# A change to a kernel

A Trainium2 kernel in raw Bass. Each change is traced through the code before it is run; then its result is given, and at the end why.

## The inputs

From the reference program:

~~~python
kernel_name = 'mk_gnn_resnorm_d2_gnn_r8_a703b8'
~~~

The reference program's inputs, by name, type and shape:

~~~text
x: float32 [6250, 160]
src: int32 [200000]
dst: int32 [200000]
edge_attr_16: float32 [200000, 16]
edge_attr_32: float32 [200000, 32]
edge_attr_4: float32 [200000, 4]
node_vec1: float32 [6250, 1]
L0_gnn_W1: float32 [64, 8, 64]
L0_gnn_W2: float32 [32, 8, 64]
L0_gnn_W3: float32 [64, 8, 32]
L0_gnn_W4: float32 [32, 8, 32]
L0_gnn_Wm: float32 [160, 160]
L0_gnn_bm: float32 [160]
L0_gnn_Wu: float32 [320, 160]
L0_gnn_bu: float32 [160]
L1_gnn_Wfc1: float32 [16, 64]
L1_gnn_Wfc2: float32 [64, 192]
L1_gnn_Wsc0: float32 [64, 64]
L1_gnn_Wsc1: float32 [32, 32]
L1_gnn_Wl1_0: float32 [64, 64]
L1_gnn_Wl1_1: float32 [32, 32]
L1_gnn_Wl2_s: float32 [96, 64]
L1_gnn_Wl2_v: float32 [96, 32]
L1_gnn_Wa: float32 [96, 1]
~~~

## The kernel

This version passes the check below. Parts that the changes do not touch are left out, as marked.

~~~python
import concourse.bass as bass
from concourse import mybir
from contextlib import ExitStack
import numpy as np
fp32 = mybir.dt.float32
bf16 = mybir.dt.bfloat16
i32 = mybir.dt.int32
ALU = mybir.AluOpType
ACT = mybir.ActivationFunctionType
AX = mybir.AxisListType
P = 128
N_NODES = 6250
# ... lines 13 to 26 left out
EP = 16
# ... lines 28 to 35 left out
MSG = 162
# ... lines 37 to 41 left out
QUAD = 4
# ... lines 43 to 62 left out
def alloc_rank(ctx, nc, g, banks, counts_only, stage="", beside=None):
    R = Rank()
    def sb(n, s, d=fp32):
        return ctx.enter_context(nc.sbuf_tensor(f"{stage}{g.name}_{n}", s, d))
    def sem(n):
        return nc.alloc_semaphore(name=f"{stage}{g.name}_{n}")
# ... lines 69 to 80 left out
    R.ones = sb("ones", [P, row])
# ... lines 82 to 99 left out
    R.s_counted = sem("counted")
# ... lines 101 to 129 left out
        last = nc.vector.tensor_tensor(
            tile[:, par, :, :], R.digits[:, d, bass.ds(step * GROUPS, GROUPS)].unsqueeze(2).broadcast_to([P, GROUPS, size]),
            C["iota"][:, 0:size].unsqueeze(1).broadcast_to([P, GROUPS, size]), ALU.is_equal)
# ... lines 133 to 138 left out
        last = nc.tensor.matmul(R.ps_h[:, q, :, :], hi, lo, start=start and q == 0, stop=stop and q == Q - 1)
# ... lines 140 to 397 left out
CHUNK = 2 * GROUPS
CHUNKS = TILES // CHUNK
class Scatter:
    def __init__(self, ctx, nc, s_begun, name, width):
        self.name, self.width = name, width
        self.stage = ctx.enter_context(nc.sbuf_tensor(f"{name}_stage", [P, 2, CHUNK, width], fp32))
# ... lines 404 to 409 left out
    for dram, at in parts:
# ... lines 411 to 425 left out
        at = bass.ds(c * CHUNK, CHUNK)
# ... lines 427 to 442 left out
def load_rank_constants(nc, ctx, sem, A, ident, ident16, iota, first, stage=""):
    G0, G1 = A["groupings"]
    def sb(n, s, d=fp32):
        return ctx.enter_context(nc.sbuf_tensor(stage + n, s, d))
# ... lines 447 to 458 left out
    consts += [(ident, A["ident"]), (iota, A["iota"])] if first else [(not_earlier32, A["not_earlier"]), (tile_end, A["tile_end"])]
# ... lines 460 to 474 left out
def gnn_kernel(nc, A, out, scratch):
    D0 = 160
    NS, NV = 64, 32
# ... lines 478 to 488 left out
    with outer:
        def sb_in(ctx, stage=""):
            return lambda n, s, d=fp32: ctx.enter_context(nc.sbuf_tensor(stage + n, s, d))
        def ps_in(ctx, stage=""):
            return lambda n, s, d=fp32: ctx.enter_context(nc.psum_tensor(stage + n, s, d))
        def sem_in(ctx, stage=""):
            return lambda n: ctx.enter_context(nc.semaphore(stage + n))
        sb = sb_in(outer)
# ... lines 497 to 500 left out
        ident = sb("ident", [P, P])
# ... lines 502 to 515 left out
        W1_ = D0 + 1
        def edges_out_of_order(engine):
            return engine.value_load(out_of_order[0:1, 0:1], min_val=0, max_val=4 * SLOTS)
        with nc.cleanup_on_exit(), ExitStack() as ctx:
            sb, ps = sb_in(ctx), ps_in(ctx)
            def sem(n):
                return nc.alloc_semaphore(name=n)
# ... lines 523 to 532 left out
            with ExitStack() as pro:
# ... lines 534 to 552 left out
                before = sb("before", [P, P])
# ... lines 554 to 580 left out
                with nc.Block() as block:
# ... lines 582 to 737 left out
                    def _(pe):
# ... lines 739 to 764 left out
                        nc.tensor.matmul(ps_n[:, 64 + SRC_BUCKETS:64 + 2 * SRC_BUCKETS], before[:, :], small[:, 0, :], start=True, stop=True).then_inc(s_sums_ps, 1)
# ... lines 766 to 784 left out
            with ExitStack() as main:
# ... lines 786 to 793 left out
                by_node = sb("by_node", [P, 2, D0, 32])
# ... lines 795 to 802 left out
                stage = sb("stage", [P, 2, EP, MSG])
                place = sb("place", [P, 2, EP], i32)
                ps_y = [ps(f"ps_y{b}", [P, 512]) for b in range(3)]
                ps_m = [ps(f"ps_m{b}", [P, 512]) for b in range(4)]
                ps_at = ps("ps_at", [P, 512])
                s_w, s_set = sem("w"), sem("set")
# ... lines 809 to 812 left out
                s_at, s_sel, s_xt_ps, s_y, s_ev = sem("at"), sem("sel"), sem("xt_ps"), sem("y"), sem("ev")
# ... lines 814 to 820 left out
                spare = [by_node[0:1, r, :, :].rearrange("o c w -> o (c w)")[:, QUAD * QUAD_EDGES:] for r in range(2)]
# ... lines 822 to 835 left out
                S_, X_, Y_, Z_ = slice(NV, NV + NS), slice(0, NV), slice(NV + NS, P), slice(P, D0)
                BZ, BS, BX, BY = (slice(8 * b, 8 * b + 8) for b in range(4))
                with nc.Block() as block:
                    @block.sync
                    def _(sp):
# ... lines 841 to 851 left out
                        for tile, dram in ((w_xy[0:64, 0:512], W1), (w_xy[0:64, 512:768], W3), (w_xy[64:96, 0:512], W2), (w_xy[64:96, 512:768], W4),
                                           (w_xy[96:128, 0:512], W2), (w_xy[96:128, 512:768], W4), (w_z[:, 0:512], W2), (w_z[:, 512:768], W4)):
                            sp.dma_start(tile, dram).then_inc(s_w, 16)
                        sp.dma_start(quarter[:, :], A["quarter"]).then_inc(s_set, 16)
                        sp.dma_start(node_no[:, :], A["node_no"]).then_inc(s_set, 16)
                        sp.dma_start(row_no[:, :], A["row_no"]).then_inc(s_set, 16)
                        sp.dma_start(pad_place[:, :], A["pad_place"]).then_inc(s_set, 16)
# ... lines 859 to 870 left out
                            sp.wait_ge(s_free, EPOCHS * 2)
                            sp.dma_start(to[:, 0:QB, :], flat[0:QB * P * QUAD_EDGES].rearrange("(b p e) -> p b e", p=P, e=QUAD_EDGES)).then_inc(s_in, 16)
                            sp.dma_start(to[0:QR, QB, :], flat[QB * P * QUAD_EDGES:].rearrange("(p e) -> p e", e=QUAD_EDGES)).then_inc(s_in, 16)
# ... lines 874 to 881 stand in the diff
                                pool.wait_ge(s_out[r], t * (16 * EP))
                                pool.sem_inc(s_begun, 1)
                            pool.wait_ge(s_place, n + 1)
                            pool.wait_ge(s_loc, n + 1)
                            for g in range(PAIRS0):
                                pool.wait_ge(s_mev, n * PAIRS0 + (BANKS + g + 1))
                                pool.sem_inc(s_begun, 1)
                                for k in (2 * g, 2 * g + 1):
                                    nc.gpsimd.indirect_dma_start(out=msgs, out_offset=bass.IndirectOffsetOnAxis(ap=place[:, r, k:k + 1], axis=0),
                                                                 in_=stage[:, r, k, :], in_offset=None).then_inc(s_out[r], 16)
# ... lines 892 to 900 left out
                    def _(dve):
                        dve.wait_ge(s_set, 96)
# ... lines 903 to 909 left out
                        def places(t, at, key, fresh, s, lo, hi):
                            def find(i):
                                if i >= 2:
                                    dve.wait_ge(s_took, t * UNITS + (i - 1))
                                elif at is not None:
# ... lines 915 to 917 left out
                            def count(i):
# ... lines 919 to 922 left out
                                elif at is not None:
# ... lines 924 to 931 left out
                            cols = slice(SPANC, 2 * SPANC) if at is None else bass.ds(at, SPANC)
                            if fresh and lo == 0:
                                if at is not None:
# ... lines 935 to 968 left out
                        def products(t, r):
                            n = t * 2 + r
                            for c, ready in ((S_, 8), (X_, YEV), (slice(NV + NS, D0), YEV)):
                                dve.wait_ge(s_ev, n * YEV + ready)
                                nc.vector.transpose(by_attr[:, r, :, c, :].rearrange("p k c h -> p c k h"), by_node[:, r, c, :]).then_inc(s_attr, 1)
# ... lines 974 to 1047 left out
                    def _(act):
# ... lines 1049 to 1052 left out
                        def keep(r, bank, at, size, c, b, factor):
                            nc.scalar.activation(by_node[:, r, c, b], bank[:, at:at + size].rearrange("p (b c) -> p c b", b=8), ACT.Copy, scale=factor).then_inc(s_ev, 1)
# ... lines 1055 to 1072 left out
                        def message(n, r, g):
                            act.wait_ge(s_msg, n * PAIRS0 + (PAIRS0 + g + 1))
                            nc.scalar.copy(stage[:, r, 2 * g:2 * g + 2, 0:D0], ps_m[g % BANKS][:, 0:2 * D0].rearrange("p (k c) -> p k c", k=2)).then_inc(s_mev, 1)
                        def epoch(t, r, counted, first=False, last=False):
# ... lines 1077 to 1079 left out
                            nc.scalar.copy(stage[:, r, :, D0 + 1], loc[:, bass.ds(n * EP, EP)]).then_inc(s_loc, 1)
                            if counted is not None:
                                act.wait_ge(s_kept, counted)
# ... lines 1083 to 1099 left out
                        act.wait_ge(s_set, 96)
# ... lines 1101 to 1115 left out
                        for c, table in enumerate((src_q, dst_q)):
                            for b in range(QB + 1):
                                rows = P if b < QB else QR
                                act.wait_ge(s_quad_ps, c * (QB + 1) + b + 1)
                                nc.scalar.copy(table[:, b * P:b * P + rows, :].rearrange("p j v -> p v j"),
                                               ps_m[b][:, :].rearrange("p (v j) -> p v j", v=QUAD)[:, :, 0:rows]).then_inc(s_tabs, 1)
                    @block.tensor
                    def _(pe):
# ... lines 1124 to 1130 left out
                        def product(bank, at, rows, cols, source, weights):
                            return nc.tensor.matmul(bank[:, at:at + cols.stop - cols.start], source[rows, :], weights[rows, cols], start=True, stop=True,
                                                    tile_position=(rows.start, 0))
# ... lines 1134 to 1212 left out
            def sem(n):
                return nc.alloc_semaphore(name=n)
# ... lines 1215 to 1314 left out
            def sem(n):
                return nc.alloc_semaphore(name="any_" + n)
# ... lines 1317 to 1357 left out
        with nc.cleanup_on_exit(), ExitStack() as ctx:
            sb, ps = sb_in(ctx, "z_"), ps_in(ctx, "z_")
            def sem(n):
                return nc.alloc_semaphore(name="z_" + n)
            RING = 2 * GPB0
            CX, CS, CY, CZ = 0, NV, NV + NS, P
# ... lines 1364 to 1379 left out
            onehot = sb("onehot", [P, 2, BATCH0, 8])
# ... lines 1381 to 1385 left out
            ones = sb("ones", [P, 1])
# ... lines 1387 to 1391 left out
            s_zero, s_w, s_prep, s_dve = (sem(n) for n in ("zero", "w", "prep", "dve"))
# ... lines 1393 to 1640 left out
        with ExitStack() as ctx:
# ... lines 1642 to 1670 left out
            ps_f = [ps(f"ps_f{r}", [P, 512]) for r in range(2)]
            ps_s = [ps(f"ps_s{r}", [P, 512]) for r in range(2)]
            WEIGHTS = 16 * 17
            s_zero, s_scaled, s_wc_ps, s_wc = (sem(n) for n in ("zero", "scaled", "wc_ps", "wc"))
# ... lines 1675 to 1680 left out
            s_f, s_fo, s_bo = sem("f"), sem("fo"), sem("bo")
            s_st = [sem(f"st{r}") for r in range(2)]
            s_w = sem("w")
            with nc.Block() as block:
                @block.sync
                def _(sp):
                    sp.wait_ge(s_zero, 2)
# ... lines 1688 to 1695 left out
                    for tile, dram in pieces:
                        sp.dma_start(tile, dram).then_inc(s_w, 16)
# ... lines 1698 to 1702 left out
                    def store(t, r):
                        i = t * 2 + r
                        at = bass.ds(i * P, P)
                        sp.wait_ge(s_fo, i + 1)
# ... lines 1707 to 1726 left out
                def _(pool):
                    nc.gpsimd.memset(wn_a[:, :], 0.0).then_inc(s_zero, 1)
                    nc.gpsimd.memset(wn_b[:, :], 0.0).then_inc(s_zero, 1)
# ... lines 1730 to 1740 left out
                def _(dve):
                    nc.vector.memset(eps[:, :], 1e-5)
                    dve.wait_ge(s_w, WEIGHTS)
                    nc.vector.tensor_scalar(wn_a[:, :], wn_a[:, :], factor1[:, 0:1], None, ALU.mult).then_inc(s_scaled, 1)
                    nc.vector.tensor_scalar(wn_b[:, :], wn_b[:, :], factor1[:, 1:2], None, ALU.mult).then_inc(s_scaled, 1)
# ... lines 1746 to 1748 left out
                    def update(t, r):
# ... lines 1750 to 1757 left out
                        dve.wait_ge(s_w, WEIGHTS)
                        dve.wait_ge(s_bn, i + 1)
                        nc.vector.bn_aggr(mean_var[:, r, :], stats[:, r, :]).then_inc(s_var, 1)
                    def normalise(j, r):
                        dve.wait_ge(s_std, j + 1)
                        nc.vector.reciprocal(rstd[:, r, :], std[:, r, :]).then_inc(s_rstd, 1)
                        dve.wait_ge(s_rstd, j + 1)
                        nc.vector.tensor_scalar(x1[:, r, :], y[:, r, :], mean_var[:, r, 0:1], rstd[:, r, :], ALU.subtract, ALU.mult).then_inc(s_x1, 1)
# ... lines 1766 to 1791 left out
                def _(act):
                    def deviation(i, r):
                        act.wait_ge(s_var, i + 1)
                        nc.scalar.activation(std[:, r, :], mean_var[:, r, 1:2], ACT.Sqrt, bias=eps[:, :]).then_inc(s_std, 1)
# ... lines 1796 to 1798 left out
                    def products(t, r, first):
# ... lines 1800 to 1803 left out
                        nc.scalar.activation(f_out[:, r, :], ps_f[r][:, 0:D0], ACT.Copy, scale=vec[:, bass.ds(j, 1)]).then_inc(s_fo, 1)
# ... lines 1805 to 1824 left out
                def _(pe):
                    pe.wait_ge(s_w, WEIGHTS)
# ... lines 1827 to 1831 left out
                    pe.wait_ge(s_scaled, 2)
# ... lines 1833 to 1842 left out
                    def transposes(j, r, first):
# ... lines 1844 to 1847 left out
                        nc.tensor.transpose(ps_t[r][:, P:2 * P], x1[:, r, NV:D0], ident[:, :]).then_inc(s_t, 1)
                    def products(j, r, first):
                        if not first:
                            pe.wait_ge(s_fo, j - 1)
                            pe.wait_ge(s_bo, j - 1)
                        pe.wait_ge(s_x1t, j + 1)
                        for bank, c in ((ps_f[r], 0), (ps_s[r], D0)):
# ... lines 1855 to 1877 left out
        with ExitStack() as ctx:
            sb, ps, sem = sb_in(ctx, "q_"), ps_in(ctx, "q_"), sem_in(ctx, "q_")
            AHEAD, BATCH = 4, 2 * QUAD
# ... lines 1881 to 1884 left out
            CX, CY, CZ, C0, CB0, CBZ = range(6)
            OUT = D0 + 2
# ... lines 1887 to 1889 left out
            wl2 = sb("wl2", [P, 6, OUT])
# ... lines 1891 to 1893 left out
            counted = sb("counted", [P, 3], bf16)
            zero = sb("zero", [P, 1])
            a16 = sb("a16", [P, AHEAD, 2, QUAD * 16])
            a4 = sb("a4", [P, AHEAD, 2, QUAD * 4])
            index = sb("index", [P, AHEAD, BATCH], i32)
            fg = sb("fg", [P, RING, QUAD, D0])
            onehot = sb("onehot", [P, AHEAD, BATCH, 32], bf16)
            onehot_sh = sb("onehot_sh", [P, AHEAD, BATCH, 4, 32])
            scal_t = sb("scal_t", [P, P])
            hidden = sb("hidden", [P, 2, PAIRS, P])
            prod = sb("prod", [P, 2, BATCH, 2, D0])
            sums = sb("sums", [P, SLOTS_E + 1, W1_])
            full = sb("full", [P, 4, W1_])
            ta = sb("ta", [P, 4, 4, 32])
            tb = sb("tb", [P, 4, 4, 32])
            base = sb("base", [P, D0])
            gate = sb("gate", [P, 4])
            y = sb("y", [P, D0])
            stats = sb("stats", [P, 6])
            mean_var = sb("mean_var", [P, 2])
            std = sb("std", [P, 1])
            rstd = sb("rstd", [P, 1])
            x2 = sb("x2", [P, D0])
            ps_t = ps("ps_t", [P, 512])
            ps_h = ps("ps_h", [P, PAIRS, P])
            ps_w = ps("ps_w", [P, 2, 2, 2, 256])
            ps_m = ps("ps_m", [P, 512])
            ps_f = ps("ps_f", [P, 512])
            s_zero, s_w, s_prep, s_scaled, s_cnt = (sem(n) for n in ("zero", "w", "prep", "scaled", "cnt"))
            s_a16 = [sem(f"a16_{h}") for h in range(AHEAD)]
            s_a4 = [sem(f"a4_{h}") for h in range(AHEAD)]
            s_fg = [sem(f"fg{i}") for i in range(RING)]
            s_index, s_hot, s_oh = sem("index"), sem("hot"), sem("oh")
            s_t, s_scal_t, s_h, s_hid, s_wt = (sem(n) for n in ("t", "scal_t", "h", "hid", "wt"))
            s_msg, s_m, s_add = sem("msg"), sem("m"), sem("add")
            s_full, s_clear, s_ft, s_fc, s_fo = (sem(n) for n in ("full", "clear", "ft", "fc", "fo"))
# ... lines 1930 to 1935 left out
            with nc.Block() as block:
                @block.sync
                def _(sp):
                    of16 = A["edge_attr_16"].rearrange("p t w -> (p t) w").rearrange("(j p v) w -> p j (v w)", p=P, v=QUAD)
                    of4 = A["edge_attr_4"].rearrange("p t w -> (p t) w").rearrange("(j p v) w -> p j (v w)", p=P, v=QUAD)
# ... lines 1941 to 1957 left out
                    sp.wait_ge(s_zero, 2)
                    for v in range(BATCH):
                        sp.dma_start(wfc1[16 * v:16 * v + 16, v // 4 * 2 + v % 2, v // 2 % 2 * 64:v // 2 % 2 * 64 + 64], A["Wfc1"]).then_inc(s_w, 16)
                    for v in range(2):
                        sp.dma_start(wfc2[64 * v:64 * v + 64, :], A["Wfc2"]).then_inc(s_w, 16)
                    sp.dma_start(in_last[:, :], A["in_last"]).then_inc(s_w, 16)
                    sp.dma_start(tile_slot[:, :], A["tile_slot"]).then_inc(s_w, 16)
                    S_, V_, A_ = A["Wl2_s"], A["Wl2_v"], A["Wa"]
                    al = D0
                    pieces = [(wl2[0:64, C0, 0:64], S_[0:64, :]), (wl2[0:64, C0, al:al + 1], A_[0:64, :]),
                              (wl2[64:96, C0, 64:96], V_[64:96, :]), (wl2[96:128, C0, 96:128], V_[64:96, :]),
                              (wl2[0:64, CX, 64:96], V_[0:64, :]), (wl2[64:96, CX, 0:64], S_[64:96, :]), (wl2[64:96, CX, al:al + 1], A_[64:96, :]),
                              (wl2[0:64, CY, 96:128], V_[0:64, :]), (wl2[96:128, CY, 0:64], S_[64:96, :]), (wl2[96:128, CY, al:al + 1], A_[64:96, :]),
                              (wl2[0:64, CZ, 128:160], V_[0:64, :]),
                              (wl2[MORE:MORE + NV, CB0, 128:160], V_[64:96, :]), (wl2[P - 1:P, CB0, al + 1:al + 2], A["ident"][0:1, 0:1]),
                              (wl2[MORE:MORE + NV, CBZ, 0:64], S_[64:96, :]), (wl2[MORE:MORE + NV, CBZ, al:al + 1], A_[64:96, :]),
                              (factor2[:, :], A["factor2"])]
                    for tile, dram in pieces:
                        sp.dma_start(tile, dram).then_inc(s_w, 16)
                    def iteration(t, tile=None, stored=None, ahead=True):
                        for h in range(AHEAD):
                            if ahead:
                                load_scalars(t + 1, h)
                                load_harmonics(t + 1, h)
                            if h == 1 and stored is not None:
                                store(stored)
                            if h == 2 and tile is not None:
                                load_base(tile)
                    iteration(0)
                    iteration(1)
                    iteration(2, 0)
# ... lines 1989 to 1997 left out
                def _(pool):
                    def gather(t, i):
# ... lines 2000 to 2004 left out
                        for v in range(QUAD):
                            nc.gpsimd.indirect_dma_start(out=fg[:, i, v, :], out_offset=None, in_=f_tab,
                                                         in_offset=bass.IndirectOffsetOnAxis(ap=index[:, i // 2, i % 2 * QUAD + v:i % 2 * QUAD + v + 1], axis=0)).then_inc(s_fg[i], 16)
# ... lines 2008 to 2013 left out
                def _(dve):
                    nc.vector.memset(wfc1[:, :, :], 0.0).then_inc(s_zero, 1)
                    nc.vector.memset(wl2[:, :, :], 0.0).then_inc(s_zero, 1)
                    nc.vector.memset(sums[:, :, :], 0.0).then_inc(s_prep, 1)
                    nc.vector.memset(counted[:, 0:1], 1.0).then_inc(s_prep, 1)
                    nc.vector.memset(counted[:, 2:3], 0.0).then_inc(s_prep, 1)
                    nc.vector.memset(zero[:, :], 0.0).then_inc(s_prep, 1)
                    def onehots(t, h):
                        k = t * AHEAD + h
                        reached(dve, s_m, (k - AHEAD + 1) * 2)
                        dve.sem_inc(s_begun, 1)
                        oh = onehot[:, h, :, :]
                        nc.vector.tensor_tensor(oh, iota[:, 0:32].unsqueeze(1).broadcast_to([P, BATCH, 32]),
# ... lines 2027 to 2033 left out
                    def message(t, h, g):
                        i, k = h * 2 + g, t * AHEAD + h
                        reached(dve, s_m, (k - 2) * 2 + g + 1)
                        dve.wait_ge(s_fg[i], (t + 1) * (16 * QUAD))
                        dve.wait_ge(s_wt, k * 2 + g + 1)
                        w = ps_w[:, g, :, :, :].rearrange("p v b w -> p (v b) w")
                        at = slice(g * QUAD, (g + 1) * QUAD)
                        for part, c in enumerate((0, 64)):
                            nc.vector.tensor_tensor(prod[:, h % 2, at, part, 0:NS], w[:, :, c:c + NS], fg[:, i, :, 0:NS], ALU.mult)
                        for part, c in enumerate((128, 160)):
                            last = nc.vector.tensor_tensor(prod[:, h % 2, at, part, NS:D0].rearrange("p v (i u) -> p v i u", u=NV),
                                                           w[:, :, c:c + NV].unsqueeze(2).broadcast_to([P, QUAD, 3, NV]),
                                                           fg[:, i, :, NS:D0].rearrange("p v (i u) -> p v i u", u=NV), ALU.mult)
                        last.then_inc(s_msg, 1)
                    def add(j):
# ... lines 2049 to 2051 left out
                        for c in range(2):
# ... lines 2053 to 2056 left out
                            nc.vector.scalar_tensor_tensor(at, ps_m[:, 0:W1_], split_q[:, c, bass.ds(j, 1)], at, ALU.mult, ALU.add).then_inc(s_add, 1)
                    def clear(i):
# ... lines 2059 to 2061 left out
                        nc.vector.tensor_copy(sums[:, bass.ds(slot, 4), :].rearrange("p b w -> p (b w)"), zero[:, :].broadcast_to([P, 4 * W1_])).then_inc(s_clear, 1)
                        dve.wait_ge(s_clear, i + 1)
                    def finish(i):
                        dve.wait_ge(s_fo, i + 1)
                        nc.vector.tensor_scalar(gate[:, 0:1], ps_f[:, D0 + 1:D0 + 2], 1.0, None, ALU.max).then_inc(s_gate, 1)
# ... lines 2067 to 2071 left out
                        nc.vector.tensor_scalar(gate[:, 3:4], ps_f[:, D0:D0 + 1], gate[:, 2:3], gate[:, 2:3], ALU.mult, ALU.mult).then_inc(s_gate, 1)
                        dve.wait_ge(s_gate, i * 4 + 4)
                        dve.wait_ge(s_base, (i + 1) * 16)
                        nc.vector.scalar_tensor_tensor(y[:, :], ps_f[:, 0:D0], gate[:, 3:4], base[:, :], ALU.mult, ALU.add).then_inc(s_y, 1)
                        dve.wait_ge(s_y, i + 1)
                        nc.vector.bn_stats(stats[:, :], y[:, :]).then_inc(s_bn, 1)
                        dve.wait_ge(s_w, WEIGHTS)
                        dve.wait_ge(s_bn, i + 1)
                        nc.vector.bn_aggr(mean_var[:, :], stats[:, :]).then_inc(s_var, 1)
                    def normalise(i):
                        dve.wait_ge(s_std, i + 1)
                        nc.vector.reciprocal(rstd[:, :], std[:, :]).then_inc(s_rstd, 1)
                        reached(dve, s_out, i * 16)
                        dve.wait_ge(s_rstd, i + 1)
                        nc.vector.tensor_scalar(x2[:, :], y[:, :], mean_var[:, 0:1], rstd[:, :], ALU.subtract, ALU.mult).then_inc(s_x2, 1)
                    def iteration(t, tile=None, before=None, last=False):
                        for h in range(AHEAD):
                            k = t * AHEAD + h
                            message(t, h, 0)
                            if not (isinstance(k, int) and k == 0):
                                add(k * 2 - 1)
                            message(t, h, 1)
                            add(k * 2)
                            if not (last and h == AHEAD - 1):
                                onehots(t + (h + 1) // AHEAD, (h + 1) % AHEAD)
                            if h == 0 and before is not None:
                                normalise(before)
                            if h == 1 and tile is not None:
                                clear(tile)
                            if h == 3 and tile is not None:
                                finish(tile)
                    onehots(0, 0)
                    dve.wait_ge(s_w, WEIGHTS)
                    nc.vector.tensor_tensor(wl2[:, :, :], wl2[:, :, :], factor2[:, :].unsqueeze(2).broadcast_to([P, 6, OUT]), ALU.mult).then_inc(s_scaled, 1)
                    nc.vector.tensor_copy(counted[:, 1:2], in_last[:, :]).then_inc(s_cnt, 1)
                    dve.wait_ge(s_prep, 4)
# ... lines 2108 to 2114 left out
                    normalise(ROUNDS - 3)
                    for i in (ROUNDS - 2, ROUNDS - 1):
                        finish(i)
                        normalise(i)
                @block.scalar
                def _(act):
# ... lines 2121 to 2128 left out
                    def indices(t, h):
                        k = t * AHEAD + h
                        for i in (2 * h, 2 * h + 1):
                            reached(act, s_fg[i], t * (16 * QUAD))
                        act.sem_inc(s_begun, 1)
                        nc.scalar.copy(index[:, h, :], src_q[:, bass.ds(k * 2, 2), :].rearrange("p j v -> p (j v)")).then_inc(s_index, 1)
                    def take(i, added):
                        slot = act.value_load(tile_slot[0:1, bass.ds(i, 1)], min_val=0, max_val=SLOTS_E - 4)
                        act.wait_ge(s_add, added)
                        reached(act, s_ft, i * 2)
                        act.sem_inc(s_begun, 1)
                        nc.scalar.copy(full[:, :, :], sums[:, bass.ds(slot, 4), :]).then_inc(s_full, 1)
                    def features(i, half):
                        reached(act, s_fo, i)
                        act.wait_ge(s_ft, i * 2 + half + 1)
                        for n, tile in enumerate((ta, tb)):
                            nc.scalar.copy(tile[:, :, 2 * half:2 * half + 2, :],
                                           ps_f[:, :].rearrange("p (q s c n) -> p s c q n", q=2, s=2, c=4)[:, n, :, :, :]).then_inc(s_fc, 1)
                    def deviation(i):
                        act.wait_ge(s_var, i + 1)
                        nc.scalar.activation(std[:, :], mean_var[:, 1:2], ACT.Sqrt, bias=eps[:, :]).then_inc(s_std, 1)
                    def iteration(t, tile=None, before=None, last=False):
                        for h in range(AHEAD):
                            k = t * AHEAD + h
                            if h == 0 and before is not None:
                                deviation(before)
                            if tile is not None:
                                if h == 0:
                                    take(tile, t * (4 * AHEAD) - 4)
                                if h in (1, 2):
                                    features(tile, h - 1)
                            if not last or h < AHEAD - 1:
                                silu(k + 1, (h + 1) % 2)
                            if not last or h < AHEAD - 2:
                                transposed(k + 2)
                            if not last:
                                indices(t + 1, h)
                    for h in range(AHEAD):
                        indices(0, h)
                    act.wait_ge(s_w, WEIGHTS)
                    transposed(0)
                    silu(0, 0)
                    transposed(1)
# ... lines 2172 to 2177 left out
                    deviation(ROUNDS - 3)
                    for i in (ROUNDS - 2, ROUNDS - 1):
# ... lines 2180 to 2182 left out
                        deviation(i)
                @block.tensor
                def _(pe):
                    def transposed(t, h):
# ... lines 2187 to 2189 left out
                        nc.tensor.transpose(ps_t[:, 0:P], a16[:, h, :, :].rearrange("p g w -> p (g w)"), ident[:, :]).then_inc(s_t, 1)
# ... lines 2191 to 2196 left out
                    def edge_weights(k, par, g):
                        pe.wait_ge(s_hid, k + 1)
                        reached(pe, s_msg, (k - 1) * 2 + g + 1)
                        for b in range(2):
                            for half in range(2):
                                rows = slice(64 * half, 64 * half + 64)
                                last = nc.tensor.matmul(ps_w[:, g, half, b, 0:192], hidden[rows, par, 2 * g + b, :], wfc2[rows, :],
                                                        start=True, stop=True, tile_position=(64 * half, 0))
                        last.then_inc(s_wt, 1)
                    def node_sums(k, h, g, ones):
# ... lines 2207 to 2209 left out
                        reached(pe, s_add, j * 2)
                        for v in range(QUAD):
                            oh_sh = onehot_sh[:, h, g * QUAD + v, :, :].rearrange("p c m -> p (c m)")
                            for c in range(4):
                                strip = slice(32 * c, 32 * c + 32)
                                nc.tensor.matmul(ps_m[strip, 0:D0], oh_sh[:, strip], prod[:, h % 2, g * QUAD + v, 1 if c < 3 else 0, :],
                                                 start=(v == 0), stop=False, tile_position=(0, 32 * c))
                        for v in range(QUAD):
                            for c in range(4):
                                strip = slice(32 * c, 32 * c + 32)
                                last = nc.tensor.matmul(ps_m[strip, D0:W1_], onehot[:, h, g * QUAD + v, :], counted[:, ones:ones + 1],
                                                        start=False, stop=(v == QUAD - 1), tile_position=(0, 32 * c))
                        last.then_inc(s_m, 1)
                    def features(i, half):
                        pe.wait_ge(s_full, i + 1)
                        if half:
                            pe.wait_ge(s_fc, i * 4 + 2)
                        else:
                            reached(pe, s_y, i)
                        for q in range(2):
                            for n, at in enumerate((0, W1_ - P)):
                                last = nc.tensor.transpose(ps_f[:, (2 * q + n) * P:(2 * q + n + 1) * P], full[:, 2 * half + q, at:at + P], ident[:, :])
                        last.then_inc(s_ft, 1)
                    def products(i):
                        pe.wait_ge(s_fc, i * 4 + 4)
                        for c in range(4):
                            nc.tensor.matmul(ps_f[:, 0:OUT], ta[:, c, :, :].rearrange("p q n -> p (q n)"), wl2[:, c, :], start=(c == 0), stop=False)
                        nc.tensor.matmul(ps_f[:, 0:OUT], tb[:, C0, :, :].rearrange("p q n -> p (q n)"), wl2[:, CB0, :], start=False, stop=False)
                        nc.tensor.matmul(ps_f[:, 0:OUT], tb[:, CZ, :, :].rearrange("p q n -> p (q n)"), wl2[:, CBZ, :], start=False, stop=True).then_inc(s_fo, 1)
                    def iteration(t, tile=None, last=False):
                        for h in range(AHEAD):
                            k, before = t * AHEAD + h, (h - 1) % AHEAD
                            first = isinstance(k, int) and k == 0
                            edge_weights(k, h % 2, 0)
                            if not first:
                                node_sums(k - 1, before, 0, 0)
# ... lines 2246 to 2250 left out
                            if not first:
                                node_sums(k - 1, before, 1, 0)
                            if tile is not None:
                                if h < 2:
                                    features(tile, h)
                                if h == 2:
                                    products(tile)
                    pe.wait_ge(s_w, WEIGHTS)
                    pe.wait_ge(s_scaled, 1)
                    pe.wait_ge(s_cnt, 1)
                    transposed(0, 0)
                    hidden_layer(0)
                    transposed(0, 1)
                    iteration(0)
                    iteration(1)
                    iteration(2, 0)
# ... lines 2267 to 2276 left out
        with ExitStack() as ctx:
# ... lines 2278 to 2289 left out
            onehot = sb("onehot", [P, AHEAD, BATCH1, 32], bf16)
# ... lines 2291 to 2295 left out
            run = sb("run", [P, 2, BATCH1, W1_])
            ones = sb("ones", [P, 1], bf16)
# ... lines 2298 to 2300 left out
            ps_m = ps("ps_m", [P, 2, 512])
            s_zero, s_w, s_prep, s_dve = (sem(n) for n in ("zero", "w", "prep", "dve"))
# ... lines 2303 to 2326 left out
            with nc.Block() as block:
                @block.sync
                def _(sp):
                    with sp.If(edges_out_of_order(sp) > 0):
                        rounds = rounds_of(sp, 1)
                        sp.wait_ge(s_zero, 1)
                        for v in range(BATCH1):
                            sp.dma_start(wfc1[16 * v:16 * v + 16, v // 4 * 2 + v % 2, v // 2 % 2 * 64:v // 2 % 2 * 64 + 64], A["Wfc1"]).then_inc(s_w, 16)
                        for v in range(2):
                            sp.dma_start(wfc2[64 * v:64 * v + 64, :], A["Wfc2"]).then_inc(s_w, 16)
# ... lines 2337 to 2346 left out
                def _(pool):
                    with pool.If(edges_out_of_order(pool) > 0):
                        rounds = rounds_of(pool, 1)
                        nc.gpsimd.memset(wfc1[:, :, :], 0.0).then_inc(s_zero, 1)
# ... lines 2351 to 2366 left out
                def _(dve):
                    with dve.If(edges_out_of_order(dve) > 0):
                        rounds = rounds_of(dve, 1)
                        nc.vector.memset(run[:, :, :, :], 0.0).then_inc(s_prep, 1)
                        nc.vector.memset(ones[:, :], 1.0).then_inc(s_prep, 1)
                        nc.vector.memset(same[:, 0:1], 0.0).then_inc(s_prep, 1)
                        dve.wait_ge(s_tab, 32)
                        nc.vector.tensor_tensor(same[:, 1:], first_node[:, 1:], first_node[:, :G1.visits - 1], ALU.is_equal).then_inc(s_prep, 1)
                        dve.wait_ge(s_prep, 4)
                        nc.vector.tensor_scalar(first_node[:, :], first_node[:, :], float(G1.width), None, ALU.mult).then_inc(s_prep, 1)
                        dve.wait_ge(s_prep, 5)
# ... lines 2378 to 2409 left out
                        def running(k, par, at, first=False):
# ... lines 2411 to 2415 left out
                            before = run[:, par, at - 1, :] if at else run[:, 1 - par, BATCH1 - 1, :]
# ... lines 2417 to 2419 left out
                            nc.vector.scalar_tensor_tensor(run[:, par, at, :], before, same[:, bass.ds(no, 1)],
                                                           ps_m[:, at // 2 % 2, v * W1_:(v + 1) * W1_], ALU.mult, ALU.add).then_inc(s_run, 1)
# ... lines 2422 to 2503 left out
                def _(pe):
                    with pe.If(edges_out_of_order(pe) > 0):
                        rounds = rounds_of(pe, 1)
                        pe.wait_ge(s_w, 160)
                        pe.wait_ge(s_prep, 5)
                        def transposed(k, first=False):
# ... lines 2510 to 2512 left out
                            nc.tensor.transpose(ps_t[:, 0:P], scal[:, :, :].rearrange("p v a -> p (v a)"), ident[:, :]).then_inc(s_t, 1)
# ... lines 2514 to 2531 left out
                        def node_sums(k, h, j, first=False):
# ... lines 2533 to 2540 left out
                            for v in range(2):
                                at = 2 * j + v
                                oh_sh = onehot_sh[:, h, at, :, :].rearrange("p c m -> p (c m)")
                                for c in range(4):
                                    strip = slice(32 * c, 32 * c + 32)
                                    nc.tensor.matmul(bank[strip, v * W1_:v * W1_ + D0], oh_sh[:, strip], prod[:, par, at, 1 if c < 3 else 0, :],
                                                     start=(v == 0), stop=False, tile_position=(0, 32 * c))
                            for v in range(2):
                                for c in range(4):
                                    strip = slice(32 * c, 32 * c + 32)
# ... lines 2551 to 2553 left out
                        def batch(t, h, first=0, last=0):
                            k, before = t * AHEAD + h, (h - 1) % AHEAD
# ... lines 2556 to 2581 left out
        with ExitStack() as ctx:
            sb, ps, sem = sb_in(ctx, "f_"), ps_in(ctx, "f_"), sem_in(ctx, "f_")
            CX, CY, CZ, C0, CB0, CBZ = range(6)
            OUT = D0 + 2
            BUCKETS = NODE_TILES * P // G1.width
            wl2 = sb("wl2", [P, 6, OUT])
# ... lines 2588 to 2593 left out
            ta = sb("ta", [P, 2, 4, 4, 32])
            tb = sb("tb", [P, 2, 4, 4, 32])
# ... lines 2596 to 2607 left out
            s_zero, s_scaled, s_first, s_t, s_ta, s_o = (sem(n) for n in ("zero", "scaled", "first", "t", "ta", "o"))
            s_cur = [[sem(f"cur{h}_{r}") for r in range(AHEAD)] for h in range(2)]
            s_last = sem("last")
# ... lines 2611 to 2614 left out
            s_w = sem("w")
# ... lines 2616 to 2632 left out
            with nc.Block() as block:
                @block.sync
                def _(sp):
                    with sp.If(edges_out_of_order(sp) > 0):
                        sp.dma_start(first_visit[:, :], scratch["tables1"]["vb"][0:BUCKETS + 1].rearrange("(o b) -> o b", o=1)).then_inc(s_first, 16)
                        sp.wait_ge(s_zero, 1)
                        S_, V_, A_ = A["Wl2_s"], A["Wl2_v"], A["Wa"]
# ... lines 2640 to 2657 left out
                def _(dve):
                    with dve.If(edges_out_of_order(dve) > 0):
# ... lines 2660 to 2684 left out
                        def normalise(t, r, first):
                            j = t * 2 + r
                            dve.wait_ge(s_std, j + 1)
                            nc.vector.reciprocal(rstd[:, r, :], std[:, r, :]).then_inc(s_rstd, 1)
                            if not first:
                                dve.wait_ge(s_out[r], t * 16)
                            dve.wait_ge(s_rstd, j + 1)
                            nc.vector.tensor_scalar(x2[:, r, :], y[:, r, :], mean_var[:, r, 0:1], rstd[:, r, :], ALU.subtract, ALU.mult).then_inc(s_x2, 1)
# ... lines 2693 to 2705 left out
                def _(act):
                    with act.If(edges_out_of_order(act) > 0):
# ... lines 2708 to 2713 left out
                        def deviation(j, r):
                            act.wait_ge(s_var, j + 1)
                            nc.scalar.activation(std[:, r, :], mean_var[:, r, 1:2], ACT.Sqrt, bias=eps[:, :]).then_inc(s_std, 1)
# ... lines 2717 to 2813 left out
    half = 2.0 ** -0.5
# ... lines 2815 to 2850 left out
~~~

## The check

Each version is built for the chip and then run in the instruction-level simulator with its race detector on. The run must end, and the outputs must be finite and agree with the reference within bounds. A version can fail by a data race, a semaphore race, a deadlock, NaN or inf, wrong values, a read of memory that it has not written, or a refusal by the build. The simulator fills memory that was never written with NaN and refuses most reads of bytes that still belong to an earlier tile.

## Change 1, to the kernel above

~~~diff
--- before.py
+++ after.py
@@ -874,8 +874,9 @@
                         sp.wait_ge(s_filled, 16 * SRC_BUCKETS)
                     @block.gpsimd
                     def _(pool):
-                        nc.gpsimd.memset(by_node[:, :, :, :], 0.0).then_inc(s_set, 16)
-                        nc.gpsimd.memset(stage[:, :, :, :], 1.0).then_inc(s_set, 16)
+                        nc.gpsimd.memset(stage[:, :, :, D0:D0 + 1], 1.0).then_inc(s_set, 16)
+                        for c, empty in ((X_, slice(16, 32)), (Z_, slice(16, 32)), (Y_, slice(16, 24)), (Y_, slice(0, 8))):
+                            nc.gpsimd.memset(by_node[:, :, c, empty], 0.0).then_inc(s_set, 4)
                         def scatter(t, r, first=False):
                             n = t * 2 + r
                             if not first:
~~~

### Trace

1. The diff has one hunk, at the head of the gpsimd block.
 - `memset(stage[:, :, :, :], 1.0)` shrinks to column `D0:D0 + 1` of `stage` [P, 2, 16, 162]; `s_set` still rises by 16.
 - The full zeroing of `by_node` [P, 2, 160, 32] becomes four memsets over (attribute, column) rectangles, each adding 4 to `s_set`. The stage memset now comes first.

2. Semaphore count. Before: 16 + 16 from this queue, plus four printed sync loads of 16, gives 96. After: 16 + 4·4 = 32, plus 64, gives 96 again. `dve.wait_ge(s_set, 96)` and `act.wait_ge(s_set, 96)` need every increment, so neither can pass early. The new increments are on compute instructions; the "DMA by 16" rule does not touch them.

3. Operand legality. The slices are SBUF fp32, all 128 partitions, at most three free dimensions: `by_node[:, :, 0:32, 16:32]` is [P, 2, 32, 16]. GpSimd may write SBUF. No allocation is added.

4. Does `stage` still get every column? MSG = 162. Columns 0:160 come from `nc.scalar.copy(stage[:, r, 2 * g:2 * g + 2, 0:D0], ...)`, for g = 0..7 covering k = 0..15. Column 161 comes from `stage[:, r, :, D0 + 1]`, which raises `s_loc`. Column 160 is the memset's, for both r and all 16 k. The scatter waits on `s_mev` and `s_loc` before it reads. ACT passed `s_set` 96 before producing these, so column 160 is ordered as well. 160 + 1 + 1 = 162, complete.

5. Who reads `by_node`? `products` transposes `by_node[:, r, c, :]` for c = S_ (32:96), X_ (0:32), and 96:160. All 32 columns of every attribute are read, so each rectangle needs a writer.

6. Who writes it? `keep(r, bank, at, size, c, b, factor)` writes `by_node[:, r, c, b]` with a group of eight columns: BZ = 0:8, BS = 8:16, BX = 16:24, BY = 24:32. The calls themselves are left out. The weights show the products: rows 0:64 hold W1 (512 = 8·64) and W3 (256 = 8·32); the 32-row vector parts hold W2 (8·64) and W4 (8·32).

7. Assigning these products by the names: W1 gives S_ at BS. W2 from the x, y and z inputs gives S_ at BX, BY and BZ. So S_ is full and may lack a memset. W3, scalar input to vector output, belongs in X_ at BX, Y_ at BY, Z_ at BZ. W4 belongs in X_, Y_ and Z_ at BS. Each vector part then has two kept groups and two empty ones.

8. Compare the memset list with that:
 - Z_: kept BZ, BS; empty 16:32. The diff clears 16:32. Matches.
 - Y_: kept BS, BY; empty 0:8 and 16:24. The diff clears both. Matches.
 - X_: kept BS, BX, that is 8:24; empty 0:8 and 24:32. The diff clears 16:32.
 
 Could X_ legitimately keep BZ? Then X_ and Z_ would share one harmonic group while none carried BX for a vector output, contrary to the names and to the symmetry of the other two parts. So X_ columns 0:8 appear to have no writer, while 16:24 is cleared and then overwritten by ACT.

9. First trip, t = 0, r = 0: the transpose of `by_node[:, 0, 0:32, :]` carries columns 0:8 into rows 0:8 of each 32-partition block of `by_attr`. A message matmul contracts over those rows. Unwritten SBUF is NaN in the simulator, and a zero or nonzero edge factor times NaN is NaN, so it reaches `ps_m`, `stage` 0:32 and the scattered rows. r = 1 is alike, and no later epoch writes the rectangle.

10. Could old bytes hide it? `by_node` is 2·160·32·4 = 40960 bytes per partition, allocated in `main` after the `pro` stack closes, so part may lie on prologue buffers with finite leftovers. Addresses are not computable from the printed lines. Leftovers would multiply z-harmonic factors and give wrong values instead. The `spare` view of row 0 and the sync load after `s_free` do not show an earlier clear.

11. Forecast: stage and the semaphore total hold. The certain gap, on the named layout, is X_ × BZ, read on every schedule from the first product; NaN in the messages is the likeliest symptom, with wrong values or a refused uninitialised read behind it. The remaining doubt is the unseen `keep` calls.

Verdict before the run: it produces NaN or inf (chance of passing: 13 in 100).

### Result

The version read memory that it had not written, or went out of bounds.

~~~text
RuntimeError: Attempt to read data for sbuf tensor by_node (id: 69) accessed memory that's potentially conflicting with
  - next_dst (line 491, 
~~~

## Trying a fix

Step 8 found this likely gap: `X_` columns 0:8. The message, cut after `(line 491, `, names a read of `by_node` (id 69) in bytes conflicting with `next_dst`: step 10's overlap. The `(X_, slice(16, 32))` entry must become 0:32, which also covers 24:32 and keeps four increments.

~~~diff
--- before.py
+++ after.py
@@ -876,5 +876,5 @@
                     def _(pool):
                         nc.gpsimd.memset(stage[:, :, :, D0:D0 + 1], 1.0).then_inc(s_set, 16)
-                        for c, empty in ((X_, slice(16, 32)), (Z_, slice(16, 32)), (Y_, slice(16, 24)), (Y_, slice(0, 8))):
+                        for c, empty in ((X_, slice(0, 32)), (Z_, slice(16, 32)), (Y_, slice(16, 24)), (Y_, slice(0, 8))):
                             nc.gpsimd.memset(by_node[:, :, c, empty], 0.0).then_inc(s_set, 4)
                         def scatter(t, r, first=False):
~~~

Every column of `X_` is now written before the first transpose, and the other three entries and the narrow `stage` memset stay. The total remains 96: 16 + 4·4 + 64. Columns 8:24 are cleared and then likely overwritten by `keep`, after `act.wait_ge(s_set, 96)`, so no race is added. The risk is a second hole in `Y_`, `Z_` or `S_`, since the `keep` calls are left out; the harmonic names make that unlikely. Chance of passing: 89 in 100.

The patched version passed the check.

The pass confirms that the gap lay in `X_`; the patched version was not run on a chip. It cures the fault by writing the missing columns, and adds no order. It gives up part of the narrowing: 8:24 is cleared although ACT likely fills it, a guess at left-out `keep` calls. "must become 0:32" is false: on that layout, entries for 0:8 and 24:32 would do, with the increments refitted to 32.

## Why change 1 failed

The rule comes from the check: most reads of bytes that still belong to an earlier tile are refused, the read by `nc.vector.transpose` here among them, so a column that this operand covers needs a writer even where its value is only zero padding. `products` transposes all 32 columns of `by_node[:, r, c, :]`. Before the change, `memset(by_node[:, :, :, :], 0.0)` wrote them all, and the wait for `s_set` 96 put that clear before the ACT writes.

On a chip nothing refuses the read: the transpose would carry leftover bytes into `by_attr`. The product that consumes `by_attr` is left out and no run shows it.

The trace in hindsight. Step 8 decided it by comparing kept and cleared groups, but the symptom forecast was not what was reported. Step 11's "NaN in the messages is the likeliest symptom" did not come about; its fallback, "a refused uninitialised read", did. Step 9's "NaN, so it reaches `ps_m`, `stage` 0:32" is false for this run, which stopped at a read of `by_node`.

Steps 6 and 7 rested on left-out `keep` calls and on names. The patched version clears all of `X_`, and change 1 already cleared 16:32, so its pass places the gap in `X_` columns 0:16 but does not separate the two groups within them. It does show that `Y_`, `Z_` and `S_` have no such gap.

Step 10's open question, whether `by_node` lies on earlier buffers, is settled by the message. Its "Leftovers would multiply z-harmonic factors and give wrong values instead" is false in this simulator, which refuses such a read, and the verdict "it produces NaN or inf" is false with it. Recounts hold: `s_set` 96, `by_node` 40960 bytes, `stage` 160 + 1 + 1 = 162.

To carry over. When a whole-buffer clear is narrowed to the columns nobody else writes, list for each part the kept groups and the cleared groups, and check that together they cover every column a later transpose reads. If the buffer may reuse freed space, a gap can be refused as another tensor's bytes before any NaN spreads.
